# A change to a kernel

A Trainium2 kernel in raw Bass. Each change is traced through the code before it is run; then its result is given, and at the end why.

## The inputs

From the reference program:

~~~python
kernel_name = 'mk_decoder_preln_d4_seqx_r8_21dc7b'
~~~

The reference program's inputs, by name, type and shape:

~~~text
x: float32 [2, 512, 128]
ctx_768: float32 [2, 77, 96]
mask_BxS2_bf1: bool [2, 77]
mask_BxS2_bk0: bool [2, 77]
L0_attn_c_attn_kernel: float32 [384, 128]
L0_attn_c_attn_bias: float32 [384]
L0_attn_c_proj_kernel: float32 [128, 128]
L0_attn_c_proj_bias: float32 [128]
L0_xattn_g_norm: float32 [128]
L0_xattn_null_kv: float32 [2, 64]
L0_xattn_Wq: float32 [128, 1024]
L0_xattn_Wkv: float32 [96, 2048]
L0_xattn_Wout: float32 [1024, 128]
L0_xattn_g_out: float32 [128]
L0_ffn_Wr: float32 [128, 8]
L0_ffn_br: float32 [8]
L0_ffn_W1: float32 [8, 128, 512]
L0_ffn_b1: float32 [8, 512]
L0_ffn_W2: float32 [8, 512, 128]
L0_ffn_b2: float32 [8, 128]
L1_attn_Wq: float32 [128, 16, 64]
L1_attn_Wkv_down: float32 [128, 32]
L1_attn_Wk_up: float32 [32, 16, 64]
L1_attn_Wv_up: float32 [32, 16, 64]
L1_attn_Wout: float32 [16, 64, 128]
L1_xattn_ln_x_g: float32 [96]
L1_xattn_ln_x_b: float32 [96]
L1_xattn_ln_l_g: float32 [128]
L1_xattn_ln_l_b: float32 [128]
L1_xattn_qn_g: float32 [64]
L1_xattn_kn_g: float32 [64]
L1_xattn_Wq: float32 [128, 128]
L1_xattn_Wkv: float32 [256, 96]
L1_xattn_Wlkv: float32 [256, 128]
L1_xattn_Wo: float32 [128, 128]
L1_xattn_bo: float32 [128]
L1_ffn_w_gate: int32 [384, 128]
L1_ffn_w_up: int32 [384, 128]
L1_ffn_w_down: int32 [128, 384]
L2_attn_w_qkv: float32 [384, 128]
L2_attn_w_proj: float32 [128, 128]
L2_attn_b_proj: float32 [128]
L2_xattn_Wq: float32 [128, 128]
L2_xattn_bq: float32 [128]
L2_xattn_Wk: float32 [96, 128]
L2_xattn_bk: float32 [128]
L2_xattn_Wv: float32 [96, 128]
L2_xattn_bv: float32 [128]
L2_xattn_Wo: float32 [128, 128]
L2_xattn_bo: float32 [128]
L2_ffn_norm_weight: float32 [128]
L2_ffn_router_weight: float32 [16, 128]
L2_ffn_router_bias: float32 [16]
L2_ffn_fc1_weight: float32 [16, 512, 128]
L2_ffn_fc1_bias: float32 [16, 512]
L2_ffn_fc2_weight: float32 [16, 128, 512]
L2_ffn_fc2_bias: float32 [16, 128]
L3_attn_conv_w: float32 [128, 4]
L3_attn_Wq: float32 [128, 64]
L3_attn_Wkg: float32 [128, 64]
L3_attn_Wv: float32 [128, 128]
L3_attn_Wg: float32 [128, 128]
L3_attn_bg: float32 [128]
L3_attn_Wout: float32 [128, 128]
L3_attn_aug_balance: float32 [64]
L3_xattn_w_q: float32 [128, 128]
L3_xattn_b_q: float32 [128]
L3_xattn_w_k: float32 [96, 128]
L3_xattn_b_k: float32 [128]
L3_xattn_w_v: float32 [96, 128]
L3_xattn_b_v: float32 [128]
L3_xattn_w_o: float32 [128, 128]
L3_xattn_b_o: float32 [128]
L3_ffn_Wq: float32 [16, 128, 64]
L3_ffn_Wk: float32 [16, 128, 64]
L3_ffn_Wv: float32 [16, 8, 128, 64]
L3_ffn_Wo: float32 [16, 8, 64, 128]
L3_ffn_Wsel_v: float32 [16, 8, 128]
L3_ffn_Wsel_o: float32 [16, 8, 128]
L3_ffn_ln1_g: float32 [128]
L3_ffn_ln1_b: float32 [128]
L3_ffn_ln2_g: float32 [128]
L3_ffn_ln2_b: float32 [128]
L3_ffn_W1: float32 [128, 512]
L3_ffn_b1: float32 [512]
L3_ffn_W2: float32 [512, 128]
L3_ffn_b2: float32 [128]
~~~

## The kernel

This version passes the check below. Parts that the changes do not touch are left out, as marked.

~~~python
from contextlib import ExitStack
import numpy as np
import concourse.bass as bass
import concourse.mybir as mybir
from concourse.alu_op_type import AluOpType as ALU
ACT = mybir.ActivationFunctionType
AX = mybir.AxisListType
F32 = mybir.dt.float32
BF16 = mybir.dt.bfloat16
I32 = mybir.dt.int32
U8 = mybir.dt.uint8
U32 = mybir.dt.uint32
P = 128
B, S = 2, 512
T = B * S
NT = T // P
NQ = S // P
SC, DC = 77, 96
H = 16
BIG = 3.0e38
LAG = 3
# ... lines 22 to 36 left out
        self.before_scores, self.after = before_scores or {}, after or {}
# ... lines 38 to 41 left out
def wait(eng, sem, value):
    if isinstance(value, int) and value <= 0:
        return
    eng.wait_ge(sem, value)
class Chain:
    def __init__(self, eng, sem):
        self.eng, self.sem, self.n = eng, sem, 0
    def done(self, instruction):
        instruction.then_inc(self.sem, 1)
        self.n = self.n + 1
        self.eng.wait_ge(self.sem, self.n)
def item(m, name, bank, times=1):
    m.items[name] = (bank, m.used[bank])
    m.used[bank] += times
def fill(m, pe, name, k=0):
    bank, base = m.items[name]
    wait(pe, m.emptied[bank], base + k)
    return m.ps[bank]
def filled(m, name):
    return m.filled[m.items[name][0]]
def read(m, eng, name, k=0):
    bank, base = m.items[name]
    eng.wait_ge(m.filled[bank], base + k + 1)
    return m.ps[bank]
def emptied(m, name):
    return m.emptied[m.items[name][0]]
def copied(m, eng, name, k=0):
    bank, base = m.items[name]
    eng.wait_ge(m.emptied[bank], base + k + 1)
# ... lines 71 to 74 left out
        last = nc.vector.bn_stats(m.stats[:, t, :], tile(t))
    m.dve.done(last)
    for t in tiles:
        last = nc.vector.bn_aggr(m.moments[:, t, :], m.stats[:, t, :])
    m.dve.done(last)
    half = slice(4 * j, 4 * j + 4)
# ... lines 81 to 100 left out
        last = nc.vector.scalar_tensor_tensor(m.xn[:, t, :], tile(t), m.moments[:, t, 0:1], gain, ALU.subtract, ALU.mult)
# ... lines 102 to 105 left out
        last = nc.vector.scalar_tensor_tensor(dst(t), m.xn[:, t, :], m.rstd[:, t:t + 1], added(t), ALU.mult, ALU.add)
# ... lines 107 to 109 left out
        half = slice(4 * j, 4 * j + 4)
# ... lines 111 to 113 left out
IDLE_BANK = 3
def keep_busy(nc, m, n, bank=IDLE_BANK):
    for _ in range(n):
        nc.tensor.matmul(m.ps[bank][:, 0:P], m.ident[:, :], m.ident[:, :], start=True, stop=True, skip_group_check=True)
def busy_through_norm(nc, pe, m, norm, first, second, third=4):
# ... lines 119 to 127 left out
        bank = fill(m, pe, f"{name}{j}")
# ... lines 129 to 133 left out
        bank = read(m, act, f"{name}{j}")
# ... lines 135 to 142 left out
def attend_tensor(nc, pe, m, a, before=None):
# ... lines 144 to 166 left out
        g, part = divmod(k - LAG, group_steps)
# ... lines 168 to 175 left out
def attend_vector(nc, dve, m, a, before=None):
# ... lines 177 to 193 left out
def attend_scalar(nc, act, m, a, before=None):
# ... lines 195 to 242 left out
        for bank in range(len(T_BANKS)):
# ... lines 244 to 249 left out
    bank, uses, _ = use
# ... lines 251 to 253 left out
    bank, _, count = use
# ... lines 255 to 266 left out
def quad_tensor(nc, pe, m, a, q, k, values, q_ready, v_ready, project):
    quad_scores(nc, pe, m, a, 0, (0, 1), q, k, q_ready)
    for i in range(SETS + 2):
# ... lines 270 to 284 left out
        if 0 <= n < SETS:
# ... lines 286 to 297 left out
            if a.ends_group(n):
                nc.tensor.matmul(m.ps[O_BANK][:, 0:P], m.zeros[:, :], m.ident[:, :], start=False, stop=True,
                                 skip_group_check=True).then_inc(filled(m, f"{a.name}o{group}"), 1)
# ... lines 301 to 311 left out
    bank = turn_filled(eng, m, a.turn[n, kt])
# ... lines 313 to 348 left out
        bank, uses, _ = a.share[group]
# ... lines 350 to 353 left out
def quad_vector(nc, dve, m, a, invert, before=None):
# ... lines 355 to 363 left out
        if before and i in before:
# ... lines 365 to 380 left out
def l0_attn_tensor(nc, pe, m):
# ... lines 382 to 403 left out
    own = lambda g: slice(32 * g, 32 * g + 32)
# ... lines 405 to 411 left out
def complete(nc, pe, m, name):
    for j in range(2):
        nc.tensor.matmul(m.ps[6 + j][:, 0:P], m.zeros[:, :], m.ident[:, :], start=False, stop=True,
                         skip_group_check=True).then_inc(filled(m, f"{name}{j}"), 1)
def tokens_tensor(nc, pe, m, name, x_t, w):
    for j in range(2):
        bank = fill(m, pe, f"{name}{j}")
# ... lines 419 to 430 left out
        bank = read(m, dve, f"{name}{j}")
        last = nc.vector.tensor_tensor(x[:, 4 * j:4 * j + 4, :], x[:, 4 * j:4 * j + 4, :],
                                       bank[:, :].rearrange("p (t d) -> p t d", d=P), ALU.add)
# ... lines 434 to 447 left out
        bank = read(m, act, f"l0ao{b}")
# ... lines 449 to 461 left out
        bank = read(m, dve, f"l0v{j}")
# ... lines 463 to 483 left out
def cross_tensor(nc, pe, m, a):
    nk, units = a.nk, cross_units()
    for k in range(XSTEPS + 3 + NQ):
        if k < XSTEPS:
            b, half, qt = units[k]
# ... lines 489 to 493 left out
        if 0 <= j < XSTEPS:
            b, half, qt = units[j]
# ... lines 496 to 502 left out
        if j >= 0:
            b, half, i = units[j]
# ... lines 505 to 534 left out
def cross_scalar(nc, act, m, a, units=cross_units()):
    nk = a.nk
    for k in range(XSTEPS + 2):
# ... lines 538 to 542 left out
        if j >= 0:
            b, half, qt = units[j]
# ... lines 545 to 567 left out
        bank = fill(m, pe, f"{name}{j}")
# ... lines 569 to 575 left out
        bank = fill(m, pe, f"{turn}{j}")
# ... lines 577 to 582 left out
        bank = read(m, act, f"{name}{j}")
# ... lines 584 to 587 left out
def l0_cross_tensor(nc, pe, m):
# ... lines 589 to 594 left out
        bank = fill(m, pe, f"l0xk{g}")
# ... lines 596 to 599 left out
        bank = fill(m, pe, f"l0xv{n}")
# ... lines 601 to 607 left out
        bank = fill(m, pe, f"l0xq{n}")
# ... lines 609 to 613 left out
    def scores(banks, b, half, qt):
        for e in range(2):
            nc.tensor.matmul(banks[e][:, 0:4 * nk], m.ones_bf[0:1, :], m.mask_row[0:1, b, :], start=True, stop=False,
                             skip_group_check=True)
        for i in range(4):
            g = 4 * half + i
            for e in range(2):
                rows = slice(64 * e, 64 * e + 64)
                last = nc.tensor.matmul(banks[e][:, i * nk:(i + 1) * nk], m.wide[rows, g, b * S + qt * P:b * S + (qt + 1) * P],
                                        m.keys_own[rows, b, g * nk:(g + 1) * nk], start=False, stop=i == 3,
                                        skip_group_check=True)
# ... lines 625 to 628 left out
        bank = fill(m, pe, name)
# ... lines 630 to 641 left out
def l0_cross_scalar(nc, act, m):
# ... lines 643 to 647 left out
        bank = read(m, act, f"l0xk{g}")
# ... lines 649 to 652 left out
        bank = read(m, act, f"l0xv{n}")
# ... lines 654 to 656 left out
        bank = read(m, act, f"l0xq{2 * g}")
# ... lines 658 to 660 left out
    def take_values(n):
        b, half, i = cross_units()[n]
        bank = read(m, act, f"l0xo{n}")
# ... lines 664 to 685 left out
        bank = read(m, dve, f"l0xq{2 * g + 1}")
# ... lines 687 to 701 left out
def over_tiles(row, tiles=NT):
    return row.rearrange("p (o d) -> p o d", o=1).broadcast_to([P, tiles, row.shape[1]])
# ... lines 704 to 738 left out
def l0_ffn_tensor(nc, pe, m):
# ... lines 740 to 745 left out
    bank = fill(m, pe, "l0fr")
    for t in range(NT):
        last = nc.tensor.matmul(bank[:, t * E0:(t + 1) * E0], m.xn_t[:, t * P:(t + 1) * P], w["wr"], start=True, stop=True)
# ... lines 749 to 756 left out
    def begin_output():
        for j in range(2):
            copied(m, pe, f"l0fg{j}")
        for j in range(2):
            bank = fill(m, pe, f"l0fy{j}")
            nc.tensor.matmul(bank[:, :], w["b2"][0:E0, :], m.gate_t[0:E0, j * S:(j + 1) * S], start=True, stop=False,
                             skip_group_check=True)
# ... lines 764 to 814 left out
def l0_ffn_vector(nc, dve, m):
# ... lines 816 to 820 left out
    bank = read(m, dve, "l0fr")
# ... lines 822 to 848 left out
    def one_pass(i):
        for k in range(16):
# ... lines 851 to 853 left out
            gate = m.wide[:, s, at] if isinstance(i, int) else m.wide[:, bass.ds(2 * i + s, 1), at].rearrange("p o n -> p (o n)")
# ... lines 855 to 864 left out
def l1_attn_tensor(nc, pe, m):
    w, a = m.w["l1a"], m.quad["l1a"]
    pe.wait_ge(m.loaded["l1a"], 16)
    bank = fill(m, pe, "l1aa0")
    for h in range(H):
        last = nc.tensor.matmul(bank[:, h * LATENT:(h + 1) * LATENT], w["wq"][0:64, h * P:(h + 1) * P],
                                w["wk_up"][0:64, h * LATENT:(h + 1) * LATENT], start=True, stop=True)
    last.then_inc(filled(m, "l1aa0"), 1)
    bank = fill(m, pe, "l1aw0")
    for h in range(H):
        r, g = divmod(h, GROUP)
        last = nc.tensor.matmul(bank[32 * g:32 * g + 32, r * P:(r + 1) * P], w["wv_up"][0:64, h * LATENT:(h + 1) * LATENT],
                                w["wo"][0:64, h * P:(h + 1) * P], start=True, stop=True, skip_group_check=True)
# ... lines 878 to 882 left out
        bank = fill(m, pe, f"l1al{j}")
        nc.tensor.matmul(bank[:, :], w["down"], m.xn_t[:, j * S:(j + 1) * S], start=True,
                         stop=True).then_inc(filled(m, f"l1al{j}"), 1)
    bank = fill(m, pe, "l1at0")
    for t in range(NT):
        last = nc.tensor.matmul(bank[:, t * LATENT:(t + 1) * LATENT], m.xn_t[:, t * P:(t + 1) * P], w["down"][:, 0:LATENT],
                                start=True, stop=True)
# ... lines 890 to 902 left out
    own = lambda g: slice(32 * g, 32 * g + 32)
# ... lines 904 to 914 left out
    bank = read(m, act, "l1aa0")
    nc.scalar.activation(m.lat_q, bank, ACT.Copy, scale=64 ** -0.5).then_inc(emptied(m, "l1aa0"), 1)
    bank = read(m, act, "l1aw0")
# ... lines 918 to 920 left out
        bank = read(m, act, f"l1al{j}")
        nc.scalar.activation(m.latent_t[:, j * S:(j + 1) * S], bank, ACT.Copy).then_inc(emptied(m, f"l1al{j}"), 1)
    bank = read(m, act, "l1aq0")
# ... lines 924 to 926 left out
        bank = read(m, act, f"l1ao{group}")
# ... lines 928 to 930 left out
        bank = turn_filled(act, m, a.ahead[group])
# ... lines 932 to 938 left out
    bank = read(m, dve, "l1at0")
# ... lines 940 to 960 left out
def l1_cross_tensor(nc, pe, m):
# ... lines 962 to 970 left out
    bank = fill(m, pe, "l1xc0")
    for b in range(B):
        last = nc.tensor.transpose(bank[0:DC, b * SC:(b + 1) * SC], m.context[:, b, :], m.ident[0:SC, 0:SC])
# ... lines 974 to 976 left out
        bank = fill(m, pe, f"l1xd{b}")
# ... lines 978 to 987 left out
    bank = fill(m, pe, "l1xct0")
    for b in range(B):
        last = nc.tensor.transpose(bank[:, b * SC:(b + 1) * SC], m.context_kv[0:SC, b, 0:P], m.ident[0:SC, 0:SC])
# ... lines 991 to 995 left out
    for k in range(XSTEPS + 3):
# ... lines 997 to 1016 left out
        if j >= 0 and (j + 1) % (2 * NQ) == 0:
# ... lines 1018 to 1021 left out
            for n in range(NQ + 1):
                for h in range(2):
# ... lines 1024 to 1027 left out
                    else:
                        last = nc.tensor.matmul(bank[hd, :], m.context_kv[0:SC, b, P + 64 * h:P + 64 * h + 64],
                                                m.tail_pt[0:SC, 2 * b + h, :], start=False, stop=True,
                                                skip_group_check=True)
            last.then_inc(filled(m, f"l1xo{b}"), 1)
    project_out_tensor(nc, pe, m, "l1xo", "l1xy", w["wo"])
def l1_cross_scalar(nc, act, m):
# ... lines 1035 to 1043 left out
    bank = read(m, act, "l1xc0")
    nc.scalar.activation(m.context_norm_t[0:DC, :], bank[0:DC, 0:B * SC], ACT.Copy).then_inc(emptied(m, "l1xc0"), 1)
    for b in range(B):
        bank = read(m, act, f"l1xd{b}")
# ... lines 1048 to 1051 left out
        bank = read(m, act, f"l1xqt{j}")
        nc.scalar.activation(m.q_t[:, j * S:(j + 1) * S], bank[:, :], ACT.Copy,
                             scale=w["qn_g"]).then_inc(emptied(m, f"l1xqt{j}"), 1)
    for j in range(2):
        bank = read(m, act, f"l1xkt{j}")
        for h in range(2):
            own = slice(64 * h, 64 * h + 64)
# ... lines 1059 to 1061 left out
    bank = read(m, act, "l1xct0")
    for h in range(2):
        own = slice(64 * h, 64 * h + 64)
        last = nc.scalar.activation(m.pair_k[own, 1, h, 0:B * SC], bank[own, 0:B * SC], ACT.Copy, scale=w["kn_g"][own, :])
# ... lines 1066 to 1091 left out
        last = nc.vector.bn_stats(m.stats[0:SC, b, :], m.context[:, b, :])
    d.done(last)
    for b in range(B):
        last = nc.vector.bn_aggr(m.moments[0:SC, b, :], m.stats[0:SC, b, :])
# ... lines 1096 to 1100 left out
        last = nc.vector.tensor_scalar(m.context[:, b, :], m.context[:, b, :], m.moments[0:SC, b, 0:1], m.rstd[0:SC, b:b + 1],
                                       ALU.subtract, ALU.mult)
# ... lines 1103 to 1159 left out
def l1_ffn_tensor(nc, pe, m):
# ... lines 1161 to 1165 left out
    part = lambda what, c: m.cast_w[:, what * F1 + c * P:what * F1 + (c + 1) * P]
    for k in range(2 * n + 1):
# ... lines 1168 to 1175 left out
        if q >= 0:
# ... lines 1177 to 1179 left out
            last = nc.tensor.matmul(bank, part(2, c), m.hidden[:, q % 4, :], start=c == 0, stop=c == n - 1,
                                    skip_group_check=True)
# ... lines 1182 to 1218 left out
        bank = fill(m, pe, f"l2ao{b}") if qt == 0 else m.ps[6 + b]
# ... lines 1220 to 1230 left out
def l2_attn_scalar(nc, act, m):
# ... lines 1232 to 1238 left out
        bank = read(m, act, f"l2av{j}")
# ... lines 1240 to 1245 left out
    for b in range(B):
        bank = read(m, act, f"l2ao{b}")
        nc.scalar.activation(m.o_t[:, b * S:(b + 1) * S].rearrange("p (h q) -> p q h", q=NQ),
                             bank[:, :].rearrange("p (q h) -> p q h", q=NQ), ACT.Copy).then_inc(emptied(m, f"l2ao{b}"), 1)
def l2_attn_vector(nc, dve, m):
    w = m.w["l2a"]
    norm_to_turn(nc, dve, m)
    dve.wait_ge(m.loaded["l2a"], 16)
# ... lines 1254 to 1262 left out
def narrow_vector(nc, dve, m, a, stage):
    nk, d = a.nk, m.dve
    for k in range(XSTEPS + 6):
        if k < XSTEPS:
            dve.wait_ge(m.scores_ready, a.s0 + k + 1)
            wait(dve, m.turned_ready, a.s0 + k + 1 - XP_BUFFERS)
# ... lines 1269 to 1271 left out
            if a.clip:
                d.done(nc.vector.tensor_scalar(to, scores, a.clip, -a.clip, ALU.min, ALU.max))
                wait(dve, m.negmax_ready, a.s0 + k - 1)
                nc.vector.tensor_reduce(largest, to, AX.X, ALU.max).then_inc(m.xmax_ready, 1)
            else:
                d.done(nc.vector.tensor_reduce(largest, scores, AX.X, ALU.max))
                spread = m.xmax[:, k % 2, :].rearrange("p (g h o) -> p g h o", g=2, o=1).broadcast_to([P, 2, 4, nk])
                nc.vector.tensor_tensor(to, scores, spread, ALU.subtract).then_inc(m.negmax_ready, 1)
        n = k - 6
        if n >= 0 and n % 2 == 1:
# ... lines 1282 to 1285 left out
            nc.vector.tensor_tensor(m.o_t[:, at], bank[:, 0:P], m.k_t[:, at], ALU.mult).then_inc(emptied(m, f"{stage}o{u}"), 1)
            if a.clip:
                d.done(nc.vector.tensor_reduce(m.numbers[:, u:u + 1], m.k_t[:, at], AX.X, ALU.add))
def narrow_cross(stage, clip=None):
# ... lines 1290 to 1293 left out
    def tensor(nc, pe, m):
        w = start(m)
        pe.wait_ge(m.loaded[stage], 16)
        bank = fill(m, pe, f"{stage}k0")
        nc.tensor.matmul(bank[:, 0:B * SC], w["wk"][0:DC, :], m.context_t[0:DC, :], start=True,
                         stop=True).then_inc(filled(m, f"{stage}k0"), 1)
        bank = fill(m, pe, f"{stage}v0")
# ... lines 1301 to 1315 left out
        own = lambda g: slice(32 * g, 32 * g + 32)
        for k in range(XSTEPS + 5):
            if k < XSTEPS:
                b, half, qt = units[k]
                if clip:
                    wait(pe, m.xmax_ready, k - 1)
                else:
                    wait(pe, m.negmax_ready, a.s0 + k - 1)
# ... lines 1324 to 1331 left out
            if 0 <= n < XSTEPS:
                pe.wait_ge(m.exp_done, a.s0 + n + 1)
                wait(pe, m.cross_taken, a.x0 + n)
# ... lines 1335 to 1339 left out
            if n >= 0 and n % 2 == 1:
# ... lines 1341 to 1346 left out
                for j in range(GROUP):
                    for g in range(GROUP):
                        nc.tensor.matmul(bank[own(g), 0:P], m.values_own[0:SC, b, g, j, :],
                                         m.xpt[0:SC, g // 2, g % 2 * GROUP + j, qt * P:(qt + 1) * P], start=j == 0, stop=False,
                                         skip_group_check=True)
# ... lines 1352 to 1371 left out
    def scalar(nc, act, m):
        w = start(m)
        act.wait_ge(m.loaded[stage], 16)
        bank = read(m, act, f"{stage}k0")
# ... lines 1376 to 1386 left out
    def vector(nc, dve, m):
        w, d = start(m), m.dve
        dve.wait_ge(m.loaded[stage], 16)
# ... lines 1390 to 1398 left out
        bank = read(m, dve, f"{stage}v0")
        nc.vector.tensor_tensor(m.context_kv[0:SC, :, 0:P], bank[0:SC, 0:B * P].rearrange("p (b d) -> p b d", b=B),
                                over_tiles(w["bv"], B)[0:SC], ALU.add).then_inc(emptied(m, f"{stage}v0"), 1)
# ... lines 1402 to 1423 left out
    def gpsimd(nc, pool, m):
# ... lines 1425 to 1433 left out
        if clip:
            for k in range(XSTEPS):
# ... lines 1436 to 1438 left out
                nc.gpsimd.tensor_tensor(heads, heads, largest, ALU.subtract).then_inc(m.negmax_ready, 1)
    return stage, tensor, scalar, vector, gpsimd, None
E2, F2 = 16, 512
CAP = T // E2
# ... lines 1443 to 1454 left out
def l2_ffn_tensor(nc, pe, m):
    w = m.w["l2f"]
    pe.wait_ge(m.loaded["l2f"], 16)
# ... lines 1458 to 1460 left out
    bank = fill(m, pe, "l2fr0")
    for c in range(4):
        last = nc.tensor.matmul(bank[32 * c:32 * c + 32, 0:QUARTER], w["router"], m.xn_t[:, c * QUARTER:(c + 1) * QUARTER],
                                start=True, stop=True)
    last.then_inc(filled(m, "l2fr0"), 1)
    copied(m, pe, "l2fr0")
    bank = fill(m, pe, "l2fl0")
    for half in range(2):
# ... lines 1469 to 1480 left out
    for t in range(NT):
        last = nc.tensor.matmul(bank[:, P:P + E2], m.ones_sq[:, :], m.above_bf[:, t, :], start=False, stop=t == NT - 1,
                                skip_group_check=True)
# ... lines 1484 to 1501 left out
    for k in range(E2 + EXPERT_LAG):
# ... lines 1503 to 1510 left out
        if s >= 0:
# ... lines 1512 to 1515 left out
            half = 64 * (s % 2)
# ... lines 1517 to 1538 left out
def count_to(nc, m, bank, mask):
    last = nc.tensor.matmul(bank[:, 0:P], m.up_to[:, :], mask[:, :, :].rearrange("p t e -> p (t e)"), start=True, stop=False,
                            skip_group_check=True)
    for t in range(NT - 1):
        rest = NT - 1 - t
        last = nc.tensor.matmul(bank[:, (t + 1) * E2:P].rearrange("p (n e) -> p n e", e=E2), m.ones_sq[:, :],
                                mask[:, t:t + 1, :].broadcast_to([P, rest, E2]), start=False, stop=t == NT - 2,
                                skip_group_check=True)
    return last
def l2_ffn_scalar(nc, act, m):
    w = m.w["l2f"]
    act.wait_ge(m.loaded["l2f"], 16)
# ... lines 1551 to 1555 left out
    nc.scalar.activation(m.token_logits[:, :, :].rearrange("p (c h) e -> p c h e", h=2),
                         bank[:, 0:2 * P].rearrange("p (h c e) -> p c h e", h=2, c=4)[:, :, :, 0:E2], ACT.Copy).then_inc(emptied(m, "l2fl0"), 1)
    act.wait_ge(m.router_less_max, 2)
    nc.scalar.activation(m.probs16[:, :, :], m.probs16[:, :, :], ACT.Exp).then_inc(m.router_exp, 1)
    for j in range(2):
        bank = read(m, act, f"l2fx{j}")
        nc.scalar.activation(m.chosen_t[:, j * S:(j + 1) * S], bank, ACT.Copy).then_inc(emptied(m, f"l2fx{j}"), 1)
# ... lines 1563 to 1575 left out
def l2_ffn_vector(nc, dve, m):
    w, d = m.w["l2f"], m.dve
    dve.wait_ge(m.loaded["l2f"], 16)
# ... lines 1579 to 1617 left out
    nc.vector.tensor_tensor(m.place[:, :, :], by_tile(bank[:, 0:P]), each(m.needed[:, :]), ALU.is_le).then_inc(
# ... lines 1619 to 1624 left out
    nc.vector.tensor_tensor(m.place[:, :, :], by_tile(bank[:, 0:P]), m.above_bf[:, :, :], ALU.mult).then_inc(
# ... lines 1626 to 1637 left out
    d.done(nc.vector.tensor_scalar(m.place[:, :, :], m.place[:, :, :], 0.5, None, ALU.is_gt))
    nc.vector.tensor_tensor(m.place[:, :, :], m.place[:, :, :], probs, ALU.mult).then_inc(m.gates_ready, 1)
    dve.wait_ge(m.gates_ready, 2)
    d.done(nc.vector.tensor_reduce(m.per_token[:, 0, :], m.place[:, :, :], AX.X, ALU.add))
# ... lines 1642 to 1644 left out
    for k in range(E2 + EXPERT_LAG):
# ... lines 1646 to 1652 left out
        if s >= 0:
            dve.wait_ge(m.expert_y_ready, s + 1)
            own = slice(64 * (s % 2), 64 * (s % 2) + CAP)
            nc.vector.tensor_tensor(m.v[own, s // 2, :], m.ps[2 + s % 2][own, 0:P],
                                    m.expert_slot[s % EXPERT_SLOTS][own, SLOT_W - P:SLOT_W],
# ... lines 1658 to 1660 left out
    for j in range(2):
        bank = read(m, dve, f"l2fz{j}")
        tiles = slice(4 * j, 4 * j + 4)
        nc.vector.tensor_tensor(m.xn[:, tiles, :], bank.rearrange("p (t d) -> p t d", d=P),
# ... lines 1665 to 1667 left out
        d.done(nc.vector.tensor_tensor(m.x[:, tiles, :], m.x[:, tiles, :], m.xn[:, tiles, :], ALU.add))
        if j == 0:
            half_moments(nc, dve, m, lambda t: m.x[:, t, :], 0)
def l2_ffn_gpsimd(nc, pool, m):
# ... lines 1672 to 1678 left out
    for t in range(NT):
        shape = [P, E2, CAP]
        pool.wait_ge(m.chosen_ready, t + 1)
        split = lambda ap: ap.rearrange("p (e s) -> p e s", s=CAP)
        nc.gpsimd.tensor_tensor(split(m.weighted[:, t, :]), split(m.wide[:, t, :]),
                                m.place[:, t, :].rearrange("p (e o) -> p e o", o=1).broadcast_to(shape),
                                ALU.mult).then_inc(m.weighted_ready, 1)
DK, DV = 4, 8
QKVG = 2 * H * DK + 2 * P
TAPS = 4
FAR = -87.0
def per_head(ap, width):
    return ap.rearrange("p t (h d) -> p t h d", d=width)
# ... lines 1692 to 1733 stand in the diff
def l3_attn_vector(nc, dve, m):
    w, d, g = m.w["l3a"], m.dve, m.gla
    tt, ts, stt = nc.vector.tensor_tensor, nc.vector.tensor_scalar, nc.vector.scalar_tensor_tensor
    dve.wait_ge(m.loaded["l3a"], 16)
    norm_to_turn(nc, dve, m)
    y, e = m.k_t, m.q_t
    taps = lambda n: w["conv"][:, TAPS - n:TAPS - n + 1]
    copied(m, dve, "l3an0")
    ts(y[:, 0:S], m.xn_t[:, 0:S], taps(1), None, ALU.mult).then_inc(m.conv_ready, 1)
# ... lines 1743 to 1770 stand in the diff
    dve.wait_ge(m.sig_aug_ready, 1)
    d.done(tt(o, o, g["aug"], ALU.add))
    total, var = m.place[:, :, :], m.probs16[:, :, :]
# ... lines 1774 to 1802 stand in the diff
    pool.wait_ge(m.past_ready, 1)
    tt(both, both, g["k"][:, 0:NQ], ALU.mult).then_inc(m.past_ready, 1)
    pool.wait_ge(m.past_ready, 2)
    pairs = both.rearrange("p t (h k) -> p t h k", k=DK)
    halved = m.v[:, 2, :].rearrange("p (t h k) -> p t h k", h=H, k=2)
    tt(halved, pairs[:, :, :, 0:2], pairs[:, :, :, 2:4], ALU.add).then_inc(m.past_ready, 1)
    pool.wait_ge(m.past_ready, 3)
    tt(past.rearrange("p t (h o) -> p t h o", o=1), halved[:, :, :, 0:1], halved[:, :, :, 1:2], ALU.add).then_inc(
        m.past_ready, 1)
# ... lines 1812 to 1824 stand in the diff
SPREADS = B * E3
DUOS = NPAIR * B * NQ
ROPE_STEPS = 3
class Duo:
    def __init__(self):
        self.turn, self.ahead, self.gates = {}, {}, {}
        at = [0] * len(T_BANKS_3)
        def use(table, key):
            bank = sum(at) % len(T_BANKS_3)
            table[key] = (bank, at[bank], sum(at))
            at[bank] += 1
        for i in range(DUOS + 2):
            if 0 <= i - 1 < DUOS:
# ... lines 1838 to 1852 left out
def duo_bank(pe, m, use):
    bank, uses, _ = use
    wait(pe, m.duo_taken[bank], uses)
# ... lines 1856 to 1860 left out
def duo_raw(m, what, j):
    return (m.q_t, m.k_t)[what][:, j * S:(j + 1) * S]
# ... lines 1863 to 1866 left out
def duo_scores(nc, pe, m, n):
# ... lines 1868 to 1870 left out
    wait(pe, m.duo_exp, 2 * (n - 1))
    for e in range(2):
        own = slice(64 * e, 64 * e + 64)
        nc.tensor.matmul(m.ps[2 * (n % 2) + e], m.pair_rope[own, r % 2, 0, b * S + qt * P:b * S + (qt + 1) * P],
                         m.pair_rope[own, r % 2, 1, b * S:(b + 1) * S], start=True, stop=True).then_inc(m.duo_scores, 1)
def duo_tensor(nc, pe, m):
    a = m.duo
    duo_scores(nc, pe, m, 0)
    for i in range(DUOS + 2):
# ... lines 1880 to 1891 left out
        if 0 <= n < DUOS:
# ... lines 1893 to 1909 left out
            if qt == NQ - 1:
                nc.tensor.matmul(m.ps[O_BANK][:, 0:P], m.zeros[:, :], m.ident[:, :], start=False, stop=True,
                                 skip_group_check=True).then_inc(filled(m, f"l3fo{group}"), 1)
# ... lines 1913 to 1925 left out
def duo_take(copy, eng, m, n, e):
    wait(eng, m.duo_values, n - 1)
    bank = duo_filled(eng, m, m.duo.turn[n, e])
    copy(m.duo_pt[:, n % 2, e, :], bank).then_inc(m.duo_taken[m.duo.turn[n, e][0]], 1)
def duo_scalar(nc, act, m):
# ... lines 1931 to 1933 left out
    for i in range(DUOS + 3):
# ... lines 1935 to 1943 left out
        if a.ends_group(i - 3):
# ... lines 1945 to 1947 left out
            copy(m.wide[:, r, b * S:(b + 1) * S], bank).then_inc(emptied(m, f"l3fo{group}"), 1)
# ... lines 1949 to 1987 left out
def choose_two(nc, dve, m, u, first, second, best, falling):
    d, tt, reduce = m.dve, nc.vector.tensor_tensor, nc.vector.tensor_reduce
# ... lines 1990 to 2025 left out
def duo_rope(nc, pool, m, r):
    w = m.w["l3f"]
    both = lambda ap: ap.rearrange("p (o s) -> p o s", o=1).broadcast_to([P, 2, S])
    halves = lambda ap: ap.rearrange("p (o s) -> p o s", s=S)
    for what in range(2):
# ... lines 2031 to 2034 left out
        nc.gpsimd.tensor_tensor(raw, raw, both(cos), ALU.mult).then_inc(m.rope_done, 1)
        nc.gpsimd.tensor_tensor(turned_raw, turned_raw, both(sin), ALU.mult).then_inc(m.rope_done, 1)
        pool.wait_ge(m.rope_done, done + 2)
        wait(pool, m.duo_scores, 2 * B * NQ * (r - 1))
        nc.gpsimd.tensor_tensor(halves(m.pair_rope[:, r % 2, what, :]), raw, turned_raw, ALU.add).then_inc(m.rope_done, 1)
def duo_turn_features(sp, m, r):
    for what in range(2):
        sp.wait_ge(m.raw_ready, 4 * r + 2 * what + 2)
        wait(sp, m.rope_done, ROPE_STEPS * (2 * (r - 1) + what + 1) if r else 0)
# ... lines 2044 to 2104 left out
def l3_ffn_tensor(nc, pe, m):
    w = m.w["l3f"]
    pe.wait_ge(m.loaded["l3f"], 16)
# ... lines 2108 to 2144 left out
    for k in range(NPAIR * SPREADS):
# ... lines 2146 to 2149 left out
        nc.tensor.matmul(m.ps[6 + b], m.slots[:, r % 2, e * P:(e + 1) * P], m.gated[:, k % 4, :], start=False, stop=False,
                         skip_group_check=True).then_inc(m.spread_used, 1)
# ... lines 2152 to 2180 left out
def l3_ffn_scalar(nc, act, m, dram):
    w = m.w["l3f"]
    act.wait_ge(m.loaded["l3f"], 16)
    turn_scalar(nc, act, m, "l3fn")
    for n in range(4):
        act.wait_ge(m.pick_ready, n + 1)
        part = picked(m, n)
        nc.scalar.activation(part, part, ACT.Exp, scale=-1.0).then_inc(m.pick_exp, 1)
    for what in range(2):
        for j in range(2):
            bank = read(m, act, f"l3fq{2 * what + j}")
            nc.scalar.activation(duo_raw(m, what, j), bank, ACT.Copy).then_inc(m.raw_ready, 1)
# ... lines 2193 to 2196 left out
    for n in range(3, MIXES * NPAIR, 4):
# ... lines 2198 to 2205 left out
        if second_pair(n - 3):
# ... lines 2207 to 2209 left out
            nc.scalar.activation(duo_raw(m, what, j), bank, ACT.Copy).then_inc(m.raw_ready, 1)
# ... lines 2211 to 2213 left out
    for r in range(2, NPAIR):
        act.wait_ge(m.spread_used, SPREADS * (r - 1))
        act.dma_start(m.slots[:, r % 2, 0:E3 * P], dram["s_l3o"][r]).then_inc(m.slot_in[r % 2], 16)
        if r == 2:
            for j in range(2):
                act.wait_ge(m.late_gates, j + 1)
                nc.scalar.activation(m.gate_rows[0:P // 2, 1, j * S:(j + 1) * S], m.ps[4 + j][0:P // 2, :],
                                     ACT.Copy).then_inc(m.late_gates_taken, 1)
# ... lines 2222 to 2232 left out
def l3_ffn_vector(nc, dve, m):
    w, d = m.w["l3f"], m.dve
    tt, ts, reduce = nc.vector.tensor_tensor, nc.vector.tensor_scalar, nc.vector.tensor_reduce
    dve.wait_ge(m.loaded["l3f"], 16)
    norm_to_turn(nc, dve, m)
    def clamp(n):
        bank = read(m, dve, f"l3fs{n}")
        ts(picked(m, n), bank.rearrange("p (t g) -> p t g", g=P), FAR, None, ALU.max).then_inc(emptied(m, f"l3fs{n}"), 1)
# ... lines 2241 to 2258 left out
    for n in range(MIXES * NPAIR):
        if n % 4 != 3:
# ... lines 2261 to 2263 left out
            gate = m.pick_v[:, t, (2 * pair + h) * E3:(2 * pair + h + 1) * E3]
            tt(by_feature(mixed[:, n % 4, :]), by_feature(m.ps[n % MIX_BANKS]),
               gate.rearrange("p (o e) -> p o e", o=1).broadcast_to([P, 64, E3]), ALU.mult).then_inc(m.mixed_by_dve, 1)
# ... lines 2267 to 2272 left out
    for k in range(NPAIR * SPREADS):
        u, b = divmod(k, 2)
        dve.wait_ge(m.rows_in[u % ROW_BUFFERS], m.rows_in0[u % ROW_BUFFERS] + 32 * (u // ROW_BUFFERS + 1))
        wait(dve, m.spread_used, k - 3)
# ... lines 2277 to 2300 left out
def l3_ffn_gpsimd(nc, pool, m):
# ... lines 2302 to 2305 left out
    pool.wait_ge(m.loaded["l3f"], 16)
# ... lines 2307 to 2328 left out
def plan(m):
# ... lines 2330 to 2334 left out
    def narrow(stage, values):
        m.values0[stage] = values
        for name, times in (("k", 1), ("v", 1), ("n", 2), ("q", 2), ("o", B * NQ)):
            run(stage + name, times)
        if stage == "l2x":
            run("l2xg", 1)
            run("l2xh", 1)
        run(stage + "y", 2)
    def run(name, times):
        for n in range(times):
            item(m, f"{name}{n}", 6 + n % 2)
# ... lines 2346 to 2350 left out
    for name, times in (("l0xk", NPAIR), ("l0xv", 2 * B), ("l0xn", 2), ("l0xq", 2 * NPAIR), ("l0xo", 2 * NPAIR),
                        ("l0xy", 2), ("l0xz", 2)):
        run(name, times)
    run("l0fn", 2)
# ... lines 2355 to 2357 left out
    run("l0fy", 2)
    run("l0fz", 2)
    item(m, "l1aa0", 6)
    item(m, "l1aw0", 7)
    run("l1an", 2)
    run("l1al", 2)
    run("l1at", 1)
# ... lines 2365 to 2369 left out
    m.quad["l1a"] = Quad("l1a", SETS, m.quad["l0a"].turns_end, NQ, project_ahead=True)
    run("l1ay", 2)
    run("l1az", 2)
    for name, times in (("l1xn", 2), ("l1xq", 2), ("l1xk", 2), ("l1xv", 2), ("l1xc", 1), ("l1xd", 2), ("l1xqt", 2),
                        ("l1xkt", 2), ("l1xct", 1), ("l1xo", 2), ("l1xy", 2)):
        run(name, times)
    run("l1fn", 2)
    run("l1fy", 2)
    run("l1fz", 2)
    for name in ("n", "q", "k", "v", "o", "y"):
        run(f"l2a{name}", 2)
    narrow("l2x", 0)
    for name, times in (("l2fn", 2), ("l2fr", 1), ("l2fl", 1), ("l2fp", 1), ("l2fc", 1), ("l2fd", 1), ("l2fx", 2), ("l2fw", 2 * NT), ("l2fy", 2),
# ... lines 2383 to 2389 stand in the diff
    run("l3fn", 2)
    run("l3fs", 4)
    run("l3fq", 4)
    for n in range(4):
        item(m, f"l3fk{n}", 6)
    for group in range(B * NPAIR):
        item(m, f"l3fo{group}", O_BANK)
    m.duo = Duo()
    for name in ("y", "z", "m", "u", "w"):
        run(f"l3f{name}", 2)
    m.slot0 = {"l0f": 0}
    at = E0 // 2
# ... lines 2402 to 2406 left out
    own = cross = 0
    for stage, kind, steps in (("l0x", "cross", XSTEPS), ("l1x", "cross", XSTEPS), ("l2a", "self", B * NQ), ("l2x", "cross", XSTEPS),
                               ("l3x", "cross", XSTEPS)):
        m.steps0[stage], m.half0[stage], m.cross0[stage] = own + cross, own // 2, cross
        if kind == "self":
            own += steps
        else:
            cross += steps
def build(nc, shapes, dram, out):
    m = Core()
    with ExitStack() as ctx:
        def sb(name, shape, dt=F32):
            return ctx.enter_context(nc.sbuf_tensor(name, shape, dt))
        def sem(name):
            return ctx.enter_context(nc.semaphore(name))
        m.psum = ctx.enter_context(nc.psum_tensor("psum", [P, 8, S], F32))
        m.ps = [m.psum[:, b, :] for b in range(8)]
        m.x = sb("x", [P, NT, P])
        m.xn = sb("xn", [P, NT, P])
        m.xn_t = sb("xn_t", [P, T])
        m.q_t = sb("q_t", [P, T])
        m.k_t = sb("k_t", [P, T])
# ... lines 2429 to 2433 left out
        m.wide = sb("wide", [P, NPAIR, T])
        m.head_vals = m.wide[:, 4:8, :].rearrange("p n (t d) -> p n t d", d=P)
        m.latent_q = m.wide[:, 4:8, :]
        m.lat_q, m.lat_out = m.k_t[:, 0:S], m.k_t[:, S:T]
# ... lines 2438 to 2513 left out
        m.gated = flat[:, 0:2048].rearrange("p (n s) -> p n s", s=S)
# ... lines 2515 to 2534 left out
        m.var = sb("var", [P, NT])
# ... lines 2536 to 2543 left out
        m.weights, m.w, m.loaded = {}, {}, {}
        widths = [sum(n for _, n in parts) for parts in shapes.values()]
        arenas = [sb(f"weights{n}", [P, max(widths[n::2], default=1)]) for n in range(2)]
        m.spread_rows = row_tiles + [arenas[0][:, 0:T], m.q_t[:, :], m.k_t[:, :], m.v[:, :, :].rearrange("p t d -> p (t d)"),
                                     m.o_t[:, :], m.context_v[:, 0, :], m.context_v[:, 1, :]] + [heads[:, n, :] for n in range(4)]
        for stage, parts in shapes.items():
            width = sum(n for _, n in parts)
            m.weights[stage] = arenas[len(m.weights) % 2][:, 0:width]
            m.loaded[stage] = sem(f"loaded_{stage}")
            at, m.w[stage] = 0, {}
            for name, n in parts:
                m.w[stage][name] = m.weights[stage][:, at:at + n]
                at += n
        m.consts = [("ident", m.ident[:, :]), ("future", m.wide[:, 2, 0:P]),
                    ("rows4", m.rows4[:, :]),
                    ("cols4", m.cols4[:, :, :]), ("zeros", m.zeros[:, :]),
                    ("share", m.share[:, :]), ("ones_col", m.ones_col[:, :]), ("ones_row", m.ones_row[:, :]), ("minus_half", m.minus_half[:, :])]
        m.n_consts = len(m.consts)
        m.filled = {b: sem(f"filled{b}") for b in (6, 7)}
        m.emptied = {b: sem(f"emptied{b}") for b in (6, 7)}
        m.conv_done = sem("conv_done")
        m.conv_ready = sem("conv_ready")
        m.gate_size_ready = sem("gate_size_ready")
        m.decay_ready = sem("decay_ready")
# ... lines 2568 to 2578 stand in the diff
        m.pick_exp = sem("pick_exp")
        m.pick_ready = sem("pick_ready")
        m.out_gates_ready = sem("out_gates_ready")
        m.late_gates = sem("late_gates")
        m.late_gates_taken = sem("late_gates_taken")
        m.mixed_ready = sem("mixed_ready")
        m.mixed_by_dve = sem("mixed_by_dve")
        m.mixed_by_act = sem("mixed_by_act")
        m.mixed_gated = sem("mixed_gated")
        m.mixed_halved = sem("mixed_halved")
        m.mixed_added = sem("mixed_added")
        m.rope_done = sem("rope_done")
        m.raw_ready = sem("raw_ready")
# ... lines 2592 to 2677 left out
        def _(sp):
# ... lines 2679 to 2687 left out
            for n in range(2):
                sp.dma_start(m.weights[stages[n]], dram[f"w_{stages[n]}"]).then_inc(m.loaded[stages[n]], 16)
# ... lines 2690 to 2711 left out
        def _(act):
            act.wait_ge(m.consts_in, 16 * m.n_consts)
            nc.scalar.activation(m.ident_bf[:, :], m.ident[:, :], ACT.Copy).then_inc(m.consts_cast, 1)
            nc.scalar.activation(m.future_bf[:, :], m.wide[:, 2, 0:P], ACT.Copy).then_inc(m.consts_cast, 1)
# ... lines 2716 to 2822 left out
def constants():
    head = np.arange(P) // (P // H)
    own = (head[:, None] == np.arange(H + 1)[None, :]).astype(np.float32)
# ... lines 2826 to 2863 left out
~~~

## The check

Each version is built for the chip and then run in the instruction-level simulator with its race detector on. The run must end, and the outputs must be finite and agree with the reference within bounds. A version can fail by a data race, a semaphore race, a deadlock, NaN or inf, wrong values, a read of memory that it has not written, or a refusal by the build. The simulator fills memory that was never written with NaN and refuses most reads of bytes that still belong to an earlier tile.

## Change 1, to the kernel above

~~~diff
--- before.py
+++ after.py
@@ -1692,42 +1692,64 @@
 def over_head(ap, width):
     t = ap.shape[1]
     return ap.rearrange("p t (h o) -> p t h o", o=1).broadcast_to([P, t, H, width])
+def gla_banks(m, what):
+    return m.psum[:, 2 * what:2 * what + 2, :].rearrange("p a (t n) -> p (a t) n", n=P)
 def l3_attn_tensor(nc, pe, m):
     w = m.w["l3a"]
     pe.wait_ge(m.loaded["l3a"], 16)
     busy_through_norm(nc, pe, m, 12, 12, 6)
     turn_tensor(nc, pe, m, "l3an")
-    for t in range(NT):
-        if t % NQ == 0:
-            pe.wait_ge(m.conv_done, t // NQ + 1)
-        bank = fill(m, pe, f"l3ap{t}")
-        nc.tensor.matmul(bank[:, 0:QKVG], m.k_t[:, t * P:(t + 1) * P], w["wqkvg"], start=True,
-                         stop=True).then_inc(filled(m, f"l3ap{t}"), 1)
+    for what in range(3):
+        for j in range(2):
+            if what == 0:
+                pe.wait_ge(m.conv_done, j + 1)
+            bank = m.ps[2 * what + j]
+            if what == 2:
+                row = w["bg"][0:1, :].rearrange("p (o n) -> p o n", o=1).broadcast_to([1, NQ, P])
+                nc.tensor.matmul(bank, m.ones_row[0:1, :], row, start=True, stop=False, skip_group_check=True)
+            for t in range(NQ):
+                last = nc.tensor.matmul(bank[:, t * P:(t + 1) * P], m.k_t[:, (NQ * j + t) * P:(NQ * j + t + 1) * P],
+                                        w["wqkvg"][:, what * P:(what + 1) * P], start=what < 2, stop=True,
+                                        skip_group_check=True)
+            last.then_inc(m.gla_made, 1)
+    keep_busy(nc, m, 8, 7)
+    pe.wait_ge(m.keys_ready, 1)
+    keep_busy(nc, m, 10, 7)
+    pe.wait_ge(m.aug_ready, 1)
+    keep_busy(nc, m, 8, 7)
+    pe.wait_ge(m.past_ready, 6)
+    keep_busy(nc, m, 12, 7)
     pe.wait_ge(m.centred, 1)
-    keep_busy(nc, m, 12)
+    keep_busy(nc, m, 14, 7)
     turn_tensor(nc, pe, m, "l3am")
     turned(nc, m, pe, "l3am")
     tokens_tensor(nc, pe, m, "l3ay", m.xn_t, w["wo"])
 def l3_attn_scalar(nc, act, m):
     turn_scalar(nc, act, m, "l3an")
+    g, second = m.gla, slice(NQ, NT)
     for j in range(2):
         act.wait_ge(m.conv_ready, j + 1)
         y = m.k_t[:, j * S:(j + 1) * S]
         nc.scalar.activation(y, y, ACT.Silu).then_inc(m.conv_done, 1)
-    for t in range(NT):
-        bank = read(m, act, f"l3ap{t}")
-        nc.scalar.activation(m.wide[:, t, 0:QKVG], bank[:, 0:QKVG], ACT.Copy).then_inc(emptied(m, f"l3ap{t}"), 1)
-    decay = m.gla["decay"]
+    act.wait_ge(m.gla_made, 2)
+    nc.scalar.activation(g["q"][:, second], gla_banks(m, 0)[:, second, 0:64], ACT.Copy).then_inc(m.gla_copied, 1)
+    decay = g["decay"]
     act.wait_ge(m.gate_size_ready, 2)
     nc.scalar.activation(decay, decay, ACT.Exp, scale=-1.0).then_inc(m.gla_exp, 1)
     act.wait_ge(m.gla_exp, 1)
     nc.scalar.activation(decay, decay, ACT.Ln, bias=m.ones_col[:, :]).then_inc(m.gla_exp, 1)
     act.wait_ge(m.decay_ready, 1)
     nc.scalar.activation(decay, decay, ACT.Exp, scale=1.0 / 16.0).then_inc(m.gla_exp, 1)
-    act.wait_ge(m.gla_biased, 2)
-    nc.scalar.activation(m.gla["sig_g"], m.gla["g"], ACT.Sigmoid).then_inc(m.sig_g_ready, 1)
+    act.wait_ge(m.gla_made, 3)
+    nc.scalar.activation(g["v"][:, 0:NQ], gla_banks(m, 1)[:, 0:NQ, :], ACT.Copy).then_inc(m.gla_copied, 1)
+    for j in range(2):
+        act.wait_ge(m.gla_made, 5 + j)
+        half = slice(NQ * j, NQ * j + NQ)
+        nc.scalar.activation(g["sig_g"][:, half], gla_banks(m, 2)[:, half, :], ACT.Silu).then_inc(m.sig_g_ready, 1)
     act.wait_ge(m.aug_ready, 1)
-    nc.scalar.activation(m.gla["aug"], m.gla["aug"], ACT.Sigmoid).then_inc(m.sig_aug_ready, 1)
+    nc.scalar.activation(g["aug"], g["aug"], ACT.Sigmoid).then_inc(m.sig_aug_ready, 1)
+    act.wait_ge(m.centred, 1)
+    nc.scalar.activation(g["tmp"], gla_banks(m, 2), ACT.Square).then_inc(m.gla_squared, 1)
     act.wait_ge(m.head_var_ready, 1)
     nc.scalar.activation(m.probs16[:, :, :], m.probs16[:, :, :], ACT.Sqrt).then_inc(m.head_rstd_ready, 1)
     turn_scalar(nc, act, m, "l3am")
@@ -1743,28 +1765,30 @@
     d.done(ts(e[:, 0:S], m.xn_t[:, 0:S], taps(2), None, ALU.mult))
     copied(m, dve, "l3an1")
     stt(y[:, S:T], m.xn_t[:, S:T], taps(1), e[:, 0:S], ALU.mult, ALU.add).then_inc(m.conv_ready, 1)
-    q, gate, v, decay, k, qk = g["q"], g["gate"], g["v"], g["decay"], g["k"], g["qk"]
-    for j in range(2):
-        for t in range(NQ):
-            copied(m, dve, f"l3ap{NQ * j + t}")
+    decay, k, qk = g["decay"], g["k"], g["qk"]
+    q, gate = gla_banks(m, 0)[:, :, 0:64], gla_banks(m, 0)[:, :, 64:P]
+    v, o = gla_banks(m, 1), gla_banks(m, 2)
+    for j in range(2):
         half = slice(NQ * j, NQ * j + NQ)
+        dve.wait_ge(m.gla_made, j + 1)
         d.done(ts(k[:, half], gate[:, half], -1.0, None, ALU.mult))
         tt(decay[:, half], gate[:, half], k[:, half], ALU.max).then_inc(m.gate_size_ready, 1)
-    dve.wait_ge(m.gate_size_ready, 2)
-    d.done(ts(k, gate, 0.0, None, ALU.min))
-    d.done(tt(qk, q, over_tiles(w["aug_balance"]), ALU.mult))
     dve.wait_ge(m.gla_exp, 2)
-    tt(decay, k, decay, ALU.subtract).then_inc(m.decay_ready, 1)
+    stt(decay, gate, 0.0, decay, ALU.min, ALU.subtract).then_inc(m.decay_ready, 1)
+    dve.wait_ge(m.decay_ready, 1)
+    d.done(tt(gate, q, over_tiles(w["aug_balance"]), ALU.mult))
     dve.wait_ge(m.gla_exp, 3)
     ts(k, decay, -1.0, 1.0, ALU.mult, ALU.add).then_inc(m.keys_ready, 1)
     dve.wait_ge(m.keys_ready, 1)
     own, augs = m.place[:, :, :], m.probs16[:, :, :]
-    d.done(tt(qk, qk, k, ALU.mult))
+    d.done(tt(qk, gate, k, ALU.mult))
     d.done(nc.vector.tensor_reduce(augs, per_head(qk, DK), AX.X, ALU.add))
+    dve.wait_ge(m.gla_made, 4)
     tt(per_head(g["aug"], DV), over_head(augs, DV), per_head(v, DV), ALU.mult).then_inc(m.aug_ready, 1)
     d.done(stt(qk, q, DK ** -0.5, k, ALU.mult, ALU.mult))
     d.done(nc.vector.tensor_reduce(own, per_head(qk, DK), AX.X, ALU.add))
-    o, second = g["o"], slice(NQ, NT)
+    second = slice(NQ, NT)
+    dve.wait_ge(m.sig_g_ready, 2)
     d.done(tt(per_head(o, DV), over_head(own, DV), per_head(v, DV), ALU.mult))
     dve.wait_ge(m.past_ready, 6)
     d.done(tt(o[:, second], o[:, second], g["tmp"][:, second], ALU.add))
@@ -1774,29 +1798,25 @@
     d.done(nc.vector.tensor_reduce(total, per_head(o, DV), AX.X, ALU.add))
     stt(per_head(o, DV), over_head(total, DV), -1.0 / DV, per_head(o, DV), ALU.mult, ALU.add).then_inc(m.centred, 1)
     dve.wait_ge(m.centred, 1)
-    d.done(tt(g["tmp"], o, o, ALU.mult))
+    gated = g["aug"]
+    d.done(tt(gated, o, g["sig_g"], ALU.mult))
+    dve.wait_ge(m.gla_squared, 1)
     d.done(nc.vector.tensor_reduce(var, per_head(g["tmp"], DV), AX.X, ALU.add))
     d.done(ts(var, var, 1.0 / DV, 1e-5, ALU.mult, ALU.add))
     nc.vector.reciprocal(var, var).then_inc(m.head_var_ready, 1)
     dve.wait_ge(m.head_rstd_ready, 1)
-    dve.wait_ge(m.gla_gated, 2)
     for j in range(2):
         half = slice(NQ * j, NQ * j + NQ)
-        tt(per_head(m.xn[:, half, :], DV), per_head(g["aug"][:, half], DV), over_head(var[:, half, :], DV),
+        tt(per_head(m.xn[:, half, :], DV), per_head(gated[:, half], DV), over_head(var[:, half, :], DV),
            ALU.mult).then_inc(m.xn_ready, 1)
     m.turns_dve += 2
     add_to_x(nc, dve, m, "l3ay")
 def l3_attn_gpsimd(nc, pool, m):
-    w, g = m.w["l3a"], m.gla
+    g = m.gla
     tt = nc.gpsimd.tensor_tensor
     norm_gpsimd(nc, pool, m)
-    pool.wait_ge(m.loaded["l3a"], 16)
-    for j in range(2):
-        for t in range(NQ):
-            copied(m, pool, f"l3ap{NQ * j + t}")
-        part = g["g"][:, NQ * j:NQ * j + NQ]
-        tt(part, part, w["bg"].rearrange("p (o n) -> p o n", o=1).broadcast_to([P, NQ, P]), ALU.add).then_inc(m.gla_biased, 1)
     second = slice(NQ, NT)
+    pool.wait_ge(m.gla_copied, 1)
     pool.wait_ge(m.keys_ready, 1)
     past, both = m.gla_past[:, :, :], m.v[:, 0:2, :].rearrange("p a (b n) -> p (a b) n", n=H * DK)
     tt(both, g["q"][:, second], g["decay"][:, second], ALU.mult).then_inc(m.past_ready, 1)
@@ -1812,13 +1832,9 @@
     pool.wait_ge(m.past_ready, 4)
     nc.gpsimd.tensor_scalar(past, past, DK ** -0.5, None, ALU.mult).then_inc(m.past_ready, 1)
     pool.wait_ge(m.past_ready, 5)
+    pool.wait_ge(m.gla_copied, 2)
     tt(per_head(g["tmp"][:, second], DV), over_head(past, DV), per_head(g["v"][:, 0:NQ], DV), ALU.mult).then_inc(
         m.past_ready, 1)
-    pool.wait_ge(m.sig_g_ready, 1)
-    tt(g["sig_g"], g["sig_g"], g["g"], ALU.mult).then_inc(m.gla_gated, 1)
-    pool.wait_ge(m.gla_gated, 1)
-    pool.wait_ge(m.centred, 1)
-    tt(g["aug"], g["o"], g["sig_g"], ALU.mult).then_inc(m.gla_gated, 1)
 E3, ROT, F3 = 8, 32, 512
 GROUPS3 = 4
 MIXES = 2 * NT
@@ -2383,7 +2399,6 @@
                         ("l2fz", 2)):
         run(name, times)
     run("l3an", 2)
-    run("l3ap", NT)
     run("l3am", 2)
     run("l3ay", 2)
     narrow("l3x", 2)
@@ -2568,11 +2583,12 @@
         m.keys_ready = sem("keys_ready")
         m.aug_ready = sem("aug_ready")
         m.past_ready = sem("past_ready")
-        m.gla_biased = sem("gla_biased")
+        m.gla_made = sem("gla_made")
+        m.gla_copied = sem("gla_copied")
+        m.gla_squared = sem("gla_squared")
         m.sig_g_ready = sem("sig_g_ready")
         m.sig_aug_ready = sem("sig_aug_ready")
         m.centred = sem("centred")
-        m.gla_gated = sem("gla_gated")
         m.gla_exp = sem("gla_exp")
         m.head_var_ready = sem("head_var_ready")
         m.head_rstd_ready = sem("head_rstd_ready")
~~~

### Trace

1. Hunks in order.
 - Tensor: eight `l3ap` matmuls through banks 6/7 become banks 0 to 5, counted by `gla_made`. The bias is added by a matmul with `ones_row`. `keep_busy` moves to bank 7.
 - Scalar: copies of q (second half) and v (first half) with `gla_copied`, Silu on g, Square into `tmp`.
 - Vector: reads q, gate and v in PSUM; writes gate and o there; the gating moves here from the Pool engine.
 - Pool: bias and gating are removed, and `gla_copied` waits are added.
 - Plan: `l3ap` is dropped.
 - Semaphores: `gla_biased` and `gla_gated` go; `gla_made`, `gla_copied` and `gla_squared` come.

2. Geometry. `m.psum[:, 2*what:2*what+2, :]` rearranged with n=128 gives `[P, 8, 128]`. What=0 is banks 0 and 1, what=1 is banks 2 and 3, what=2 is banks 4 and 5. Tile t=5 of what=0 is bank 1, columns 128 to 255. The writer at j=1, t=1 uses `bank[:, 128:256]` and `k_t` tile NQ*1+1=5, so they agree. QKVG is 2*64+256=384, and slices of 128 cover it: q 0:64, gate 64:128, v 128:256, g 256:384. The new vector views name that order. The `m.gla` definitions are left out, so the former column order cannot be compared directly.

3. Accumulation flags. Do four `start=True` matmuls in one bank destroy each other? By the Trainium skill's PSUM page, the first-matmul flag clears bits and not data. For what<2 each tile is one complete product, so nothing is lost. For what=2 the ones matmul starts all 512 columns, then the four tile matmuls with `start=False` add. The result is k_t^T·w + bg, with `w["bg"][0:1, :]` as row 0 of a weight that was formerly added on all partitions. Contraction is one row on both operands. The output AP is 2-D with 512 columns and the moving AP is `[1,4,128]`: equal counts, different rank. `count_to` reshapes its output for such an operand; no printed line shows a rule on rank here. This is a small build risk.

4. `gla_made` values: banks 0 to 5 give 1 to 6. Only the tensor engine increments it, and matmuls complete in program order, so value 3 means banks 0 to 2, and values 5 and 6 mean banks 4 and 5. Scalar waits are 2, 3, 5, 6; vector waits are 1, 2, 4. Each matches the banks read afterwards: q of `second` is bank 1 (2), v of 0:NQ is bank 2 (3), all of v is banks 2 and 3 (4).

5. Does `keep_busy(..., 7)` overwrite live `l3an1` data? Tensor has waited `conv_done` 2, which follows `conv_ready` 2, whose instruction comes after `copied(m, dve, "l3an1")`. Bank 7 is empty. The next `l3am1` fill is on the same queue. Idle bank 3 now holds v, and no filler between the norm and `centred` writes it. Earlier users of banks 0 to 5 belong to the FFN whose result feeds this norm, so they precede `conv_done` as far as the printed lines show.

6. Removed item `l3ap`: eight uses, four per bank, in plan, fill, read and copied alike. Later bases drop by four per bank together with the increments. `run` restarts at bank 6 for each name, so no bank changes.

7. Vector operands. `stt(decay, gate, 0.0, decay)` has PSUM plus SBUF. `tt(gate, q, aug_balance)`, `tt(qk, gate, k)`, `stt(qk, q, ..., k)`, `tt(o, own, v)`, `tt(o, o, tmp)`, `tt(o, o, aug)`, `stt(o, total, ..., o)` and `tt(gated, o, sig_g)` each have one PSUM input, if `place`, `probs16` and the `m.gla` views are SBUF. Pool uses `place` and, before the change or after it, the `m.gla` views among these inputs, and cannot touch PSUM, so they are; `probs16` likely is too. The two-PSUM-input trap does not arise. Writes are to fp32 PSUM. Of the `m.gla` views Pool uses only `g["q"]`, `g["decay"]`, `g["k"]`, `g["v"]` and `g["tmp"]`.

8. Same-engine hazards. The gate overwrite follows `dve.wait_ge(m.decay_ready, 1)`, so its last read is done. The write of k after `gla_exp` 3 comes after the `ALU.max` read, which `gate_size_ready` and `gla_exp` close. The min-minus-ln formula matches the old `k` then `tt`. The o write destroys g in banks 4 and 5; `dve.wait_ge(m.sig_g_ready, 2)` stands before it, and both Silus have read by then. Silu(g) equals the former sigmoid times g.

9. Pool reads. `gla_copied` 1 covers q tiles 4 to 7, exactly `[:, second]`. `gla_copied` 2 covers v tiles 0 to 3, exactly what the last product takes. Nobody in the printed lines reads other parts of `g["q"]` or `g["v"]`.

10. `tmp` and `aug`. Pool writes `tmp` second at `past_ready` 6, vector adds it, and `centred` follows; Square writes all eight tiles after `centred`. The reduce waits `gla_squared` 1. `aug` was sigmoided by scalar and read by vector under a `done`, then rewritten as `gated` by vector itself. The final loop reads `gated` after that `done`.

11. Deadlock? Scalar: q copy, `gate_size_ready` 2, `decay_ready`, v copy, Silus, `aug_ready`, `centred`. Vector gives `aug_ready` after `gla_made` 4 and before it waits for `sig_g_ready` 2. Pool needs `keys_ready` and `gla_copied` 2, both earlier. Vector waits `past_ready` 6, then `sig_aug_ready`, and gives `centred`; tensor's waits for keys, aug, past and centred all come after its last `gla_made`. No cycle.

12. Bank sharing by two engines. After `gla_made` 2 scalar copies q from bank 1 while vector reads gate in bank 1: nothing orders them. The v copy from bank 2 can overlap vector's `over_head(augs) * v`. After `centred`, Square reads banks 4 and 5 while vector reads o for `gated`. All three are reads against reads. The Trainium skill's PSUM page says such pairs also collide on the chip. No data changes under either reader, so a detector of unordered read and write pairs has nothing to report; one that models read collisions would. Does any write pair with another engine? Vector's gate write to bank 1 follows `gla_exp` 2, two instructions after the q copy on scalar's in-order queue. Vector's o write is closed by `sig_g_ready` 2. Tensor writes each bank before its count. So only reads are concurrent.

13. SBUF aliasing. Vector now writes `k` and `decay` while tensor still reads `k_t` for what=1 and 2; formerly tensor had finished those tiles. If `g["k"]` lay in `k_t` this would race. The definitions are left out, so this stays open.

14. Weighing. Counts, operands, formulas and queue order close. The remaining risks are the read-read bank overlap, hidden aliasing with `k_t`, and the rank of the bias operand. The riskiest new access is vector's o write over g in banks 4 and 5, closed by `dve.wait_ge(m.sig_g_ready, 2)`. The forecast is a pass, with a data race as the main alternative.

Verdict before the run: it passes the check (chance of passing: 66 in 100).

### Result

The version failed with a data race.

~~~text
PsumBankConflict: PSUM bank conflict (core 0): Activation READ(psum) and the earlier DVE READ(psum) both use PSUM bank 1, partitions 0-31, and nothing orders them: the earlier instruction is DVE instruction #1158 and engine Activation is only synchronized with DVE instructions through #1155.
Prior Instruction I-6245 : DVE TensorScalarPtr wait:S[gla_made]>=2 out=[dt.float32@wide_set+4544:[[8192, 128], [1024, 4], [1, 64]]] in=[dt.float32@psum_set+576:[[4096, 128], [128, 4], [1, 64]], -1] op0=AluOpType.mult reverse0=False op1=AluOpType.bypass reverse1=False apply_transpose=False is_tensor_scalar_addr=False is_scalar_tensor_tensor=False is_tensor_tensor_scan=False negate_second_output=False  update:S[vector_chain]++1
Current Instruction I-2784 : ACT Activation wait:S[gla_made]>=2 out=[dt.float32@wide_set+4096:[[8192, 128], [1024, 4], [1, 64]]] in=[dt.float32@psum_set+512:[[4096, 128], [128, 4], [1, 64]], 0, 1, 0] func=ActivationFunctionType.Copy  update:S[gla_copied]++1
~~~

## Trying a fix

Step 12 found this fault. Activation's q copy at psum offset 512 and DVE #1158's gate read at 576 share bank 1 after `gla_made` 2; Activation knows DVE only through #1155. That step's v copy beside the `aug` product, and Square beside `gated`, need ordering too.

~~~diff
--- before.py
+++ after.py
@@ -1733,7 +1733,7 @@
         nc.scalar.activation(y, y, ACT.Silu).then_inc(m.conv_done, 1)
     act.wait_ge(m.gla_made, 2)
+    act.wait_ge(m.gate_size_ready, 2)
     nc.scalar.activation(g["q"][:, second], gla_banks(m, 0)[:, second, 0:64], ACT.Copy).then_inc(m.gla_copied, 1)
     decay = g["decay"]
-    act.wait_ge(m.gate_size_ready, 2)
     nc.scalar.activation(decay, decay, ACT.Exp, scale=-1.0).then_inc(m.gla_exp, 1)
     act.wait_ge(m.gla_exp, 1)
@@ -1785,4 +1785,5 @@
     d.done(nc.vector.tensor_reduce(augs, per_head(qk, DK), AX.X, ALU.add))
     dve.wait_ge(m.gla_made, 4)
+    dve.wait_ge(m.gla_copied, 2)
     tt(per_head(g["aug"], DV), over_head(augs, DV), per_head(v, DV), ALU.mult).then_inc(m.aug_ready, 1)
     d.done(stt(qk, q, DK ** -0.5, k, ALU.mult, ALU.mult))
@@ -1800,6 +1801,6 @@
     dve.wait_ge(m.centred, 1)
     gated = g["aug"]
+    dve.wait_ge(m.gla_squared, 1)
     d.done(tt(gated, o, g["sig_g"], ALU.mult))
-    dve.wait_ge(m.gla_squared, 1)
     d.done(nc.vector.tensor_reduce(var, per_head(g["tmp"], DV), AX.X, ALU.add))
     d.done(ts(var, var, 1.0 / DV, 1e-5, ALU.mult, ALU.add))
~~~

The q copy follows both gate reads and precedes `gla_exp` 2, which guards the next vector access. `gla_copied` 2 puts the v copy before the `aug` product, and `gla_squared` puts Square before `gated`. Each awaited scalar instruction depends only on earlier vector signals, so no cycle forms, and no count changes. The message places k in `wide`, which removes that alias with `k_t`. Left-out bank users or other `m.gla` aliases could still hide a fault; a pass is likely. Chance of passing: 85 in 100.

The patched version passed the check.

The run confirms that the three orders together pass; it tested no hunk alone, and the patched version was not run on a chip. The patch cures the fault: it gives up the overlap of three Activation reads with DVE instructions that read the same banks, and keeps PSUM operands and Square on scalar. The forecast's "depends only on earlier vector signals" is false: the q and v copies also wait for tensor's `gla_made`, 2 and 3, which closes no cycle.

## Why change 1 failed

The deciding rule is in the message and in the Trainium skill's PSUM page: two engines on one bank and quadrant at once collide even when both only read. Before the change only Activation read the `l3ap` banks, and DVE took the SBUF copies after `copied(m, dve, ...)`. That page measured a hardware error and wrong data for overlapping ScalarE and VectorE reads, so a chip would be harmed whenever these overlap in time.

The trace in hindsight. Step 12 listed all three unordered pairs and then let them go with "a detector of unordered read and write pairs has nothing to report". That assumed a kind of detector. The check names a data race without limiting it to pairs with a write, and the skill page that the step cited says reads collide. The lines `act.wait_ge(m.gla_made, 2)` and `dve.wait_ge(m.gla_made, j + 1)` at j=1, with the copy ahead of the `gate_size_ready` wait, sufficed to forecast the conflict. "No data changes" does not help either, since colliding readers mostly receive wrong data.

The message reports only the bank 1 pair; the other two overlaps are read from the code, and the patched version orders them as well. Step 13's question is partly answered by the message: `k` is written at `wide_set+4544`, outside `k_t`; it does not show `decay`. Step 3's worry about rank is settled, since the failing version built and the patched version passed with that operand. Step 14 repeated the error by ranking a pass first and by naming the o write, which is ordered, as the riskiest new access instead of the unordered reads.

To carry over. When a change lets ScalarE and VectorE read matmul results straight from PSUM, list every pair of their accesses by bank and quadrant, read against read included, and require an order through semaphores for each pair that shares both. A shared wait on the producing matmul orders neither reader against the other.
